# A change to a kernel

A Trainium2 kernel in Tile. Each change is traced through the code before it is run; then its result is given, and at the end why.

## The inputs

From the reference program:

~~~python
kernel_name = 'mk_sandwich_d2_jaxref_r8_4a3301'
~~~

The reference program's inputs, by name, type and shape:

~~~text
L0_attn_x: float32 [2, 1024, 128]
L0_attn_Wq: float32 [512, 128]
L0_attn_Wk: float32 [512, 128]
L0_attn_Wv: float32 [1024, 128]
L0_ffn_gate_w: float32 [8, 128]
L0_ffn_w1: float32 [8, 128, 128]
L0_ffn_b1: float32 [8, 128]
L0_ffn_w2: float32 [8, 128, 128]
L0_ffn_b2: float32 [8, 128]
L0_ffn_w3: float32 [8, 128, 128]
L0_ffn_b3: float32 [8, 128]
L0_ffn_sw1: float32 [256, 128]
L0_ffn_sw2: float32 [256, 128]
L0_ffn_sw3: float32 [128, 256]
L1_attn_Wq: float32 [128, 128]
L1_attn_bq: float32 [128]
L1_attn_Wk: float32 [128, 128]
L1_attn_bk: float32 [128]
L1_attn_Wv: float32 [128, 128]
L1_attn_bv: float32 [128]
L1_attn_Wo: float32 [128, 128]
L1_attn_bo: float32 [128]
L1_ffn_wqkv: float32 [2, 128, 1536]
L1_ffn_q_scale: float32 [2, 64]
L1_ffn_k_scale: float32 [2, 64]
L1_ffn_wo: float32 [2, 512, 128]
L1_ffn_ln_g: float32 [2, 128]
L1_ffn_ln_b: float32 [2, 128]
L1_ffn_w1: float32 [2, 128, 682]
L1_ffn_b1: float32 [2, 682]
L1_ffn_w2: float32 [2, 341, 128]
L1_ffn_b2: float32 [2, 128]
~~~

## The kernel

This version passes the check below. Parts that the changes do not touch are left out, as marked.

~~~python
from contextlib import ExitStack
from itertools import chain
import numpy as np
import concourse.bass as bass
import concourse.tile as tile
from concourse import mybir
from concourse._compat import with_exitstack
F32 = mybir.dt.float32
F32R = mybir.dt.float32r
F16 = mybir.dt.float16
BF16 = mybir.dt.bfloat16
I32 = mybir.dt.int32
AF = mybir.ActivationFunctionType
ALU = mybir.AluOpType
AX = mybir.AxisListType
PSUM = bass.MemoryType.PSUM
ENGINES = [getattr(mybir.EngineType, n) for n in ("PE", "DVE", "Activation", "Pool")]
B, N, D = 2, 1024, 128
NT = N // 128
# ... lines 20 to 23 left out
class Core:
    def __init__(self, tc, A):
        self.tc, self.nc, self.A = tc, tc.nc, A
        self.last = {}
        self.side = []
    def pool(self, name, bufs, side, **kw):
        return self.tc.tile_pool(name=name, bufs=bufs, side=side, reuse_waits="tile", **kw)
    def psum(self, name, bufs):
        return self.tc.tile_pool(name=name, bufs=bufs, space=PSUM, reuse_waits="tile")
    def f(self, ap):
        return ap.bitcast(F32)
    def mm3(self, out, lh, ll, rh, rl, start=True, stop=True, **kw):
        mm = self.nc.tensor.matmul
        mm(out, lh, rh, start=start, stop=False, **kw)
        mm(out, lh, rl, start=False, stop=False, **kw)
        mm(out, ll, rh, start=False, stop=stop, **kw)
# ... lines 40 to 47 left out
        for _ in range(3):
# ... lines 49 to 52 left out
    def exp_tables(self, after=None):
# ... lines 54 to 57 left out
    def ln_stats(self, pool, src, T=NT, newton=False):
        nc = self.nc
        st = pool.tile([128, T, 6], F32, name="ln_st")
# ... lines 61 to 84 left out
    def ln_to(self, pool, dst, src, mv, rstd, scalar=False):
        if scalar:
            T = len(dst)
# ... lines 88 to 124 left out
    def ln_steps(self, pool, dst, src, per=2):
        nc, T = self.nc, len(dst)
        st = pool.tile([128, T, 6], F32, name="ln_st")
# ... lines 128 to 146 left out
    def add_ln_steps(self, pool, X, src, T, t0, per=2):
# ... lines 148 to 150 left out
    def transposed_steps(self, ps_pool, xn, c, hi, lo, copy=None):
        s = slice(512 * c, 512 * c + 512)
        ps = self.transposed(ps_pool, xn, c)
# ... lines 154 to 160 left out
    def add_ln(self, pool, X, src, T=NT, t0=0, y=None, scalar=False):
# ... lines 162 to 171 left out
        ps = ps_pool.tile([128, 512], F32, name="sm")
# ... lines 173 to 183 left out
def phase1(k, X):
    nc, A = k.nc, k.A
    H, R = 8, 64
    QSCALE = 16.0
    MSCALE = 64.0
    with ExitStack() as es:
        pool = lambda name, bufs: es.enter_context(k.pool(name, bufs, "left"))
        wp = pool("p1w", 1)
        xp = pool("p1x", 1)
        x2 = pool("p1y", 2)
        qp = pool("p1q", 2)
        pp = pool("p1p", 2)
# ... lines 196 to 208 left out
        V = [[wp.tile([128, NT, 2, D + 1], F16, name=f"V{i}{n}") for n in "hl"] for i in range(2)]
# ... lines 210 to 214 left out
        S = {}
        def tokens(b):
            xn = tp.tile([128, NT, D], F32, name="xn")
            xTh, xTl = x2.tile([128, N], F16, name="xTh"), x2.tile([128, N], F16, name="xTl")
            for c in range(2):
                src = X[:, NT * b + 4 * c : NT * b + 4 * c + 4, :]
                dst = [xn[:, 4 * c + t, :] for t in range(4)]
# ... lines 222 to 226 left out
                hi, _ = k.split_r(xTh[:, s], xTl[:, s], k.transposed(ps_sm, xn, c))
# ... lines 228 to 231 left out
        def project(pair, which):
            b, a = pair // 4, pair % 4
            xTh, xTl = S["x", b]
# ... lines 235 to 240 left out
            hi, lo = qp.tile([128, N], F16, name=n + "h"), qp.tile([128, N], F16, name=n + "l")
            S[n, pair] = hi, lo
            scaled(hi, lo, flat(ps), QSCALE / VSCALE)
        def values_of(pair, c):
            b, a = pair // 4, pair % 4
            xTh, xTl = S["x", b]
# ... lines 247 to 255 left out
        rows = (slice(0, 64), slice(64, 128))
        def maxima(n):
            u, i = n // 8, n % 8
            pair, t, c = u // 2, 4 * (u % 2) + i // 2, i % 2
# ... lines 260 to 280 left out
        def scores(n):
            u, j = n // 8, n % 8
            pair, c = u // 2, u % 2
            (qh, ql), (kh, kl), m = S["q", pair], S["k", pair], S["m", u]
            ks, qs = slice(128 * j, 128 * j + 128), slice(512 * c, 512 * c + 512)
            st = big()
# ... lines 287 to 293 left out
            hl = pp.tile([128, 2, 2, 512], F16, name="hl", bufs=18)
            nc.scalar.copy(hl[:, 0], p)
            S["lo"] = nc.gpsimd.tensor_tensor(hl[:, 1], p, hl[:, 0], ALU.subtract)
            S["p", n] = hl
        def values(n):
            u, i = n // 8, n % 8
            pair, c, e = u // 2, u % 2, i % 2
# ... lines 301 to 304 left out
            for j in range(NT):
                hl = S["p", 8 * u + j]
                k.mm3(po, hl[:, 0, e, ts], hl[:, 1, e, ts], vh[:, j, e, :], vl[:, j, e, :], start=j == 0, stop=j == NT - 1)
        def accumulate(n):
            u, i = n // 8, n % 8
            pair, c, e = u // 2, u % 2, i % 2
            b, h, t = pair // 4, 2 * (pair % 4) + e, 4 * c + i // 2
            po = S.pop(("u", n))
# ... lines 313 to 325 left out
        steps = B * H // 2 * 16
# ... lines 327 to 331 left out
        for _ in tokens(0):
# ... lines 333 to 342 left out
        done = 0
        ahead = 12
        lag = 9
# ... lines 346 to 383 left out
def phase2(k, X):
    nc, A = k.nc, k.A
    E = 8
    with ExitStack() as es:
# ... lines 388 to 394 left out
        work = lambda: gp.tile([128, NT, 128], F32, name="work")
# ... lines 396 to 400 left out
        W = {}
# ... lines 402 to 409 left out
        S = {}
        def tokens(b, xp):
# ... lines 412 to 416 left out
            xTh = xp.tile([128, N], F32R, name="xTh")
            xTl = xp.tile([128, N], F32R, name="xTl")
# ... lines 419 to 427 left out
        def gates(b, xp):
# ... lines 429 to 434 left out
            bc = lambda ap: ap.unsqueeze(2).to_broadcast([128, NT, E])
# ... lines 436 to 447 left out
            other = sc.unsqueeze(2).to_broadcast([128, NT, E, E])
            nc.vector.tensor_tensor(cmp, other, mine, ALU.is_gt)
            nc.vector.tensor_tensor(c2, other, mine, ALU.is_equal)
            yield
            nc.vector.tensor_tensor(c2, c2, k.tri.unsqueeze(1).to_broadcast([128, NT, E, E]), ALU.mult)
            nc.vector.tensor_tensor(cmp, cmp, c2, ALU.add)
            rank = gp.tile([128, NT, E], F32, name="rank")
            nc.vector.tensor_reduce(rank, cmp, AX.X, ALU.add)
            rows = work()
            nc.gpsimd.memset(rows, 0.0)
            for o in (0, 32):
                nc.vector.tensor_scalar(rows[:, :, o : o + E], rank, 1.5, None, ALU.is_lt)
            nc.vector.tensor_tensor(rows[:, :, 64 : 64 + E], sc, rows[:, :, 0:E], ALU.mult)
            yield
            rT = xp.tile([128, N], F32R, name="rT")
            sT = gp.tile([128, N], F32, name="sT")
            for c in range(2):
                s = slice(512 * c, 512 * c + 512)
                ps = k.transposed(ps_sm, rows, c)
                nc.scalar.copy(rT[0:64, s], ps[0:64, :])
                nc.scalar.copy(sT[64 : 64 + E, s], ps[64 : 64 + E, :])
                yield
            sd = dp.tile([E, N], F32, name="sd")
# ... lines 471 to 475 left out
        def biases():
# ... lines 477 to 480 left out
            nc.vector.tensor_tensor(b3r[32:64, :], b3n[32:64, :], k.f(b3r[32:64, :]), ALU.subtract)
            bc = lambda ap, d: ap.unsqueeze(d).to_broadcast([128, E, D])
            nc.vector.tensor_tensor(b3s, bc(k.f(b3r), 1), bc(k.bsel, 2), ALU.mult)
        sw3 = sp.tile([128, 2, D], F32, name="sw3")
        nc.sync.dma_start(sw3, A["t_sw"][:, 4:6, :])
        for n in ("sw", "w1", "w3"):
            yield from load(sp, n, 4 if n == "sw" else E, work(), nc.gpsimd)
# ... lines 488 to 494 left out
        ps_big = es.enter_context(k.psum("p2b", 3))
        xp = pool("p2z", 2)
        vp = pool("p2v", 2)
        op = pool("p2o", 2)
        wp = pool("p2w", 1)
        x1 = pool("p2y", 1)
        w2 = wp.tile([128, E, D], F32, name="w2")
        nc.sync.dma_start(w2, A["t_w2"])
        def outs(b):
            S[b] += (xp.tile([128, N], F32, name="yT"),)
        wl = lambda n, i: (W[n][0][:, i, :], W[n][1][:, i, :])
        def product(ps, w, hi, lo, start=True):
            for c in range(2):
                s = slice(512 * c, 512 * c + 512)
                k.mm3(ps[:, c, :], *w, hi[:, s], lo[:, s], start=start)
        def tile_of(name, dt=F32, **kw):
            return vp.tile([128, N], dt, name=name, **kw)
        def fetch(b, e):
            if e >= 0:
                sb = tile_of("sb")
                S["dma"] = nc.sync.dma_start(sb, S[b][4][e, :].partition_broadcast(128))
                S["s", b, e] = sb
        def stage_a(b, e):
            xT, xTh, xTl = S[b][:3]
            if e < 0:
                S["x", b, e] = xTh, xTl
                return
            xs = tile_of("xs")
            nc.vector.tensor_tensor(xs, xT, S.pop(("s", b, e)), ALU.mult)
            xh, xl = tile_of("xh", F32R, bufs=3), tile_of("xl", F32R, bufs=3)
            nc.scalar.copy(xh, xs)
            S["xl"] = nc.gpsimd.tensor_tensor(xl, xs, k.f(xh), ALU.subtract)
            S["x", b, e] = xh, xl
        def stage_b(b, e):
            xh, xl = S.pop(("x", b, e))
            p1, p3 = big(), big()
            h = tile_of("h", bufs=3)
            x3 = tile_of("x3")
            if e < 0:
                product(p1, wl("sw", e + 2), xh, xl)
                S["silu"] = nc.scalar.activation(x3, flat(p1), AF.Silu)
                product(p3, wl("sw", e + 4), xh, xl)
                nc.vector.tensor_tensor(h, flat(p3), x3, ALU.mult)
            else:
                product(p1, wl("w1", e), xh, xl)
                S["silu"] = silu = nc.scalar.activation(h, flat(p1), AF.Silu, bias=b1(e))
                if (b, e) == units[-1]:
# ... lines 542 to 545 left out
                product(p3, wl("w3", e), xh, xl, start=False)
            if e >= 0:
                nc.scalar.copy(x3, flat(p3))
            S["h", b, e] = h, x3
        def stage_c(b, e):
            h, x3 = S.pop(("h", b, e))
# ... lines 552 to 556 left out
            if e == -2:
                nc.scalar.copy(yT, flat(p2))
                return
            if e < 0:
                nc.vector.tensor_tensor(yT, flat(p2), yT, ALU.add)
                return
            y = op.tile([128, N], F32, name="y")
            S["mult"] = nc.vector.scalar_tensor_tensor(y, flat(p2), b2(e), x3, ALU.add, ALU.mult)
            (nc.gpsimd if e % 2 else nc.vector).tensor_tensor(yT, yT, y, ALU.add)
        def finish(b):
            yT = S[b][5]
            for c in range(2):
# ... lines 569 to 572 left out
                k.add_ln(xp, X, lambda t: ps[:, t, :], 4, NT * b + 4 * c)
        units = [(b, e) for b in range(B) for e in range(-2, E)]
        n = len(units)
        ahead = chain(tokens(1, x1), gates(1, x1))
        for i in range(-2, n + 3):
            if 0 <= i < n:
                if units[i][1] == -2:
                    outs(units[i][0])
                stage_b(*units[i])
            if 0 <= i - 1 < n:
                stage_c(*units[i - 1])
            if i + 2 < n:
                stage_a(*units[i + 2])
            if 0 <= i + 4 < n:
                fetch(*units[i + 4])
            if i == 2:
                for f in k.later:
                    f(xp)
                k.later.clear()
            if i >= 2:
                next(ahead, 0)
                next(ahead, 0)
            for b in range(B):
                if i - 2 == units.index((b, E - 1)):
                    finish(b)
            if i >= 13:
                k.tick(S["silu"], S["dma"], S["xl"], S["mult"])
                k.tick(S["silu"], S["dma"], S["xl"], S["mult"])
def phase3(k, X):
    nc, A = k.nc, k.A
    G, HD = 4, 8
    with ExitStack() as es:
        pool = lambda name, bufs: es.enter_context(k.pool(name, bufs, "left"))
        cp = pool("p3c", 1)
        xp = pool("p3x", 1)
        ps_sm = k.ps_sm
        work = lambda: xp.tile([128, NT, D], F32, name="work")
        causal = cp.tile([128, 2, 128], BF16, name="causal")
# ... lines 611 to 621 stand in the diff
        bvo = cp.tile([128, 2, D], F32, name="bvo")
        for i, n in enumerate(("bv", "bo")):
# ... lines 624 to 633 stand in the diff
            wqk[n] = h, l
            yield
        wvo = {}
        for n in "vo":
            w = work()[:, 0, :]
            nc.sync.dma_start(w, A["L1_attn_W" + n])
            h = cp.tile([128, D], F32R, name=f"w{n}h")
            l = cp.tile([128, D], F32R, name=f"w{n}l")
            k.split_r(h, l, w)
            wvo[n] = h, l
            yield
        S = {}
        def tokens(b):
            Xb = X[:, NT * b : NT * b + NT, :]
            mv, rstd = k.ln_stats(xp, lambda t: Xb[:, t, :])
            yield
            xn = work()
            xTh = xp.tile([128, N], F32R, name="xTh")
            xTl = xp.tile([128, N], F32R, name="xTl")
            S["x", b] = xTh, xTl
            for c in range(2):
                for t in range(4 * c, 4 * c + 4):
                    k.ln_apply(xn[:, t, :], Xb[:, t, :], mv, rstd, t)
                yield
                ps = k.transposed(ps_sm, xn, c)
                s = slice(512 * c, 512 * c + 512)
                k.split_r(xTh[:, s], xTl[:, s], ps)
                yield
        yield from tokens(0)
        yield "main"
        wp = pool("p3w", 1)
        pp = pool("p3p", 4)
# ... lines 666 to 690 stand in the diff
                ps = ps_sm.tile([128, 4, D], F32, name="sm")
                for i in range(4):
                    ts = slice(512 * c + 128 * i, 512 * c + 128 * i + 128)
                    k.mm3(ps[:, i, :], xTh[:, ts], xTl[:, ts], *wvo["v"])
# ... lines 695 to 782 stand in the diff
            c, j = order[n % 12]
# ... lines 784 to 803 stand in the diff
                S["ot", n] = ot
        def outputs(n):
            if ("ot", n) not in S:
                return
            ot = S.pop(("ot", n))
            u, c = n // 12, order[n % 12][0]
# ... lines 810 to 816 stand in the diff
            nc.vector.tensor_tensor(dst, ps[:, :, :, 0:HD], ri.unsqueeze(3).to_broadcast([128, 4, 4, HD]), ALU.mult)
            if g == G - 1:
                ends.append(finish(b, c))
        ends = []
        def finish(b, c):
            yield
            oh = op.tile([128, 512], F32R, name="oh", bufs=1)
# ... lines 824 to 830 stand in the diff
            nc.vector.tensor_tensor(ps, ps, bvo[:, 1, :].unsqueeze(1).to_broadcast([128, 4, D]), ALU.add)
# ... lines 832 to 872 stand in the diff
    WS = 256.0
    with ExitStack() as es:
        pool = lambda name, bufs: es.enter_context(k.pool(name, bufs, "right"))
        cp = pool("p4c", 1)
        ps_sm = k.ps_sm
        mask = cp.tile([128, 2, 128], BF16, name="mask")
        nc.gpsimd.dma_start(mask, A["c_mask"])
        mask0 = cp.tile([128, 2, 128], BF16, name="mask0")
        nc.gpsimd.dma_start(mask0, A["c_mask0"])
        identb = cp.tile([128, 128], BF16, name="identb")
        nc.gpsimd.tensor_copy(identb, k.ident)
        pick = cp.tile([128, H, 128], F16, name="pick")
        nc.sync.dma_start(pick, A["c_pick4"])
        fac = cp.tile([128, NT], F32, name="fac")
        nc.sync.dma_start(fac, A["c_fac"])
        sh = cp.tile([128, 2, 128], F32, name="sh")
        nc.sync.dma_start(sh, A["c_shift"])
        yield
        Z = [cp.tile([128, 4, 256], F16, name=f"Z{i}") for i in range(2)]
        mz = [cp.tile([128, 128], F16, name=f"mz{i}") for i in range(2)]
        mTs = [cp.tile([128, 128], F16, name=f"mT{i}") for i in range(3)]
        for m in mTs:
            nc.sync.dma_start(m, A["c_rows4"][int(m is mTs[2])])
        for i in range(2):
            nc.sync.dma_start(Z[i], A["c_none"])
            nc.sync.dma_start(mz[i], A["c_none"][:, 0, 0:128])
        F = [cp.tile([128, NT, D], F32, name="F0")]
        yield
        def normalize(b):
            x = [X[:, NT * b + t, :] for t in range(NT)]
            yield from k.ln_steps(cp, [F[b][:, t, :] for t in range(NT)], lambda t: x[t])
        W = {}
        def weights(l, own, work):
            def split(name, shape, src):
                w = work(shape)
                nc.sync.dma_start(w, src)
                yield
                nc.gpsimd.tensor_scalar(w, w, WS, None, ALU.mult)
                yield
                h, lo = own.tile(shape, F16, name=name + "h"), own.tile(shape, F16, name=name + "l")
                nc.scalar.copy(h, w)
                yield
                nc.gpsimd.tensor_tensor(lo, w, h, ALU.subtract)
                return h, lo
            wq = yield from split("wq", [128, 1024], A["L1_ffn_wqkv"][l][:, 0:1024])
            qs = own.tile([128, 2, 2, HD], F32, name="qs")
            nc.sync.dma_start(qs, A["t_qks"][l].partition_broadcast(128))
            tab = own.tile([128, 4, NT, HD], F32, name="tab")
# ... lines 921 to 927 left out
            for j in range(4):
                yield
                nc.gpsimd.tensor_tensor(tab[:, j], tab[:, j], qs[:, j // 2, j % 2, :].unsqueeze(1).to_broadcast([128, NT, HD]), ALU.mult)
# ... lines 931 to 934 left out
            nc.gpsimd.tensor_scalar(col[:, 0:3], col[:, 0:3], WS, None, ALU.mult)
            W[l] = *wq, wo, *w1, w2, col, tab, *wv
        S = {}
        xc = [[cp.tile([128, 1], F16, name=f"xc{b}{n}") for n in "hl"] for b in range(B)]
        late_half = slice(64, 128)
        places = [ps_sm]
        def stage_x(l, b, c):
            hTh = cp.tile([128, 512], F16, name="hTh", bufs=2)
            hTl = cp.tile([128, 512], F16, name="hTl", bufs=2)
# ... lines 944 to 946 left out
            for h, x in zip((hTh, hTl), xc[b]):
                nc.scalar.copy(h[late_half, 0:1], x[late_half] if c else k.zero[late_half])
# ... lines 949 to 951 left out
        def work0(shape):
            t = k.acc.rearrange("p t d -> p (t d)")
            n = int(np.prod(shape[1:]))
            return t[:, :n] if len(shape) == 2 else t[:, :n].rearrange("p (a d) -> p a d", d=D)
        yield from normalize(0)
        yield from weights(0, cp, work0)
# ... lines 958 to 961 left out
        wp = pool("p4w", 1)
        F.append(wp.tile([128, NT, D], F32, name="F1"))
        sp = pool("p4s", 2)
        ps = [es.enter_context(k.psum(f"p4{n}", b)) for n, b in zip("xyz", (3, 3, 1))]
        turn = [6]
        def bank(kind=None):
            turn[0] = (turn[0] + 1) % 7
            return ps[turn[0] // 3].tile([128, 512], F32, name="b1")
        class FromBank:
            tile = staticmethod(lambda shape, dt, name: bank())
        def from_bank(shape, dt):
            t = bank()
            if dt == F16:
                t = t.bitcast(F16)
            return t[:, :shape[1]]
        from_sm = lambda shape, dt: ps_sm.tile(shape, dt, name="sm")
# ... lines 978 to 983 left out
        RV = 6
        RK = 5
        K, V, Vs = [None] * RK, [None] * RV, [None] * RV
        for i in reversed(range(RV)):
            if i < RK:
                K[i] = wp.tile([128, H, 192], F16, name=f"K{i}")
            V[i] = wp.tile([128, H, HD + 1], F32, name=f"V{i}")
            Vs[i] = wp.tile([128, H, HD + 1], F32, name=f"Vs{i}")
        xm = [wp.tile([128, 64], F32, name=f"xm{b}") for b in range(B)]
# ... lines 993 to 995 left out
        engine = lambda n, i: ENG[n] if SPAN[0] <= i < SPAN[1] else EDGE.get(n, ENG[n])
        eng = lambda n, i=8: {"a": nc.scalar, "d": nc.vector, "p": nc.gpsimd}[engine(n, i)]
        def cpy(n, dst, src, i=8):
            (nc.scalar.copy if engine(n, i) == "a" else eng(n, i).tensor_copy)(dst, src)
        keep = k.tc.keep_in_program_order
        heads = lambda ap: ap.rearrange("p (h d) -> p h d", d=HD)
        where = lambda i: (i // 16, i // 8 % 2, i % 8)
        pair = lambda ap: ap.rearrange("p (a e) d -> p a (e d)", e=2)
# ... lines 1004 to 1007 left out
        def stage_a(i):
            l, b, t = where(i)
            wqh, wql, tab = W[l][0], W[l][1], W[l][7]
            hTh, hTl = S["h", l, b, t // 4]
            ts = slice(128 * (t % 4), 128 * (t % 4) + 128)
            rot = ep.tile([128, 2, H, HD], F32, name="rot", bufs=3)
            t2 = ep.tile([128, 2, H, HD], F32, name="t2")
            sq = sq_place
            for j in range(2):
                pj = bank("a")
                js = slice(512 * j, 512 * j + 512)
                k.mm3(pj, hTh[:, ts], hTl[:, ts], wqh[:, js], wql[:, js])
                pv = heads(pj)
                nc.scalar.activation(sq[:, j], pv, AF.Square)
                bc = lambda ap, m: ap.unsqueeze(1).to_broadcast([128, H, m])
                nc.vector.tensor_tensor(rot[:, j], pv, bc(tab[:, 2 * j, t, :], HD), ALU.mult)
                halves = lambda ap: ap.rearrange("p h (e d) -> p h e d", e=2)
                sin = tab[:, 2 * j + 1, t, :].rearrange("p (e d) -> p e d", e=2).unsqueeze(1).to_broadcast([128, H, 2, 32])
                nc.vector.tensor_tensor(halves(t2[:, j]), halves(pv)[:, :, ::-1, :], sin, ALU.mult)
            S["a", i] = rot, t2, sq
        def stage_a1(i):
            rot, t2, sq = S.pop(("a", i))
            for j in (1, 0):
                eng("ra" if j else "rb", i).tensor_tensor(rot[:, j], rot[:, j], t2[:, j], ALU.add)
# ... lines 1032 to 1035 left out
        def stage_a2(i):
# ... lines 1037 to 1040 left out
            exp = nc.scalar.activation(y, z, AF.Exp, scale=-0.5)
# ... lines 1042 to 1094 left out
        def stage_c(i):
# ... lines 1096 to 1102 left out
            for a in range(4):
                for w in range(2):
                    for e, pg in enumerate(pgs):
                        r = slice(64 * e, 64 * e + 64)
                        nc.tensor.matmul(
# ... lines 1108 to 1112 left out
                            tile_position=(64 * e, 64 * w),
# ... lines 1114 to 1117 left out
            if t < NT - 1:
                dst = K[(i + 1) % RK][:, :, 0:64]
# ... lines 1120 to 1129 left out
        def stage_d(i):
# ... lines 1131 to 1134 left out
            for g in range(2):
                st = bank("d").rearrange("p (h w n) -> p h w n", h=4, w=2)
# ... lines 1137 to 1146 left out
        def stage_e(i):
# ... lines 1148 to 1150 left out
            for g in range(2):
                po = bank("e")[:, : 4 * (HD + 1)].rearrange("p (h d) -> p h d", d=HD + 1)
                for j in range(4):
                    for w in range(2):
                        nc.tensor.matmul(
# ... lines 1156 to 1160 left out
                            tile_position=(0, 64 * w),
# ... lines 1162 to 1182 left out
        def stage_g(l, b, t0, T, last):
# ... lines 1184 to 1218 left out
            nc.scalar.activation(hg, ps[:, :n], AF.Identity, scale=col[:, 7:8], bias=col[:, 8:9])
            gh = sp.tile([128, 512], F16, name="gh", bufs=1)[:, :n]
            gl = sp.tile([128, 512], F16, name="gl", bufs=1)[:, :n]
            nc.scalar.activation(gh, ps[:, :n], AF.Identity, scale=col[:, 7:8], bias=col[:, 8:9])
            (nc.vector if last else eng("gl")).tensor_tensor(gl, hg, gh, ALU.subtract)
            yield
            ges = []
            for i in range(3):
                pg = bank("g")[:, :n]
                k.mm3(pg, w1h[:, 3 + i, :], w1l[:, 3 + i, :], gh, gl)
                ge = sp.tile([128, 512], F32, name="ge", bufs=3)[:, :n]
                gelu = nc.scalar.activation(ge, pg, AF.Gelu, bias=col[:, 3 + i : 4 + i], scale=1 / WS)
                k.chain("tables", [gelu.ins])
                ges.append(ge)
            k.exp_tables(gelu)
            yield
            for i, u in enumerate(ges):
                pa = bank("g")[:, :n]
                k.mm3(pa, w1h[:, i, :], w1l[:, i, :], gh, gl)
                nc.vector.scalar_tensor_tensor(u, pa, col[:, i : i + 1], u, ALU.add, ALU.mult)
# ... lines 1239 to 1245 left out
            nc.scalar.activation(yT, py, AF.Identity, bias=col[:, 6:7], scale=1 / WS)
# ... lines 1247 to 1250 left out
            nc.vector.tensor_tensor(F[b][:, g, :], x[:, g, :], ps, ALU.add)
            if l == 1:
# ... lines 1253 to 1259 left out
                nc.vector.tensor_tensor(F[b][:, g, :], F[b][:, g, :], X[:, NT * b + t0 : NT * b + t0 + T, :], ALU.add)
                dst = k.out[b].rearrange("(t p) d -> p t d", p=128)[:, g, :]
                nc.sync.dma_start(dst, F[b][:, g, :])
# ... lines 1263 to 1268 left out
        def advance():
            gens[:] = [g for g in gens if k.in_line(next, g, 0) is None]
        def later(steps):
            while True:
                with ExitStack() as after:
                    for ins in (k.last["tables"], S["kl"].ins, S["kd"].ins):
                        after.enter_context(k.tc.issue_after(ins))
                    if next(steps, steps) is steps:
# ... lines 1277 to 1279 left out
        while i < 32 + late[-1] or gens:
            if i == 2:
                gens.append(normalize(1))
            if i == 3:
                own = es.enter_context(k.pool("p4v", 1, "right"))
            if i == 7:
                gens.append(later(weights(1, own, lambda shape: own.tile(shape, F32, name=f"w{shape[1]}"))))
            for step in ("b0", "a2", "b2", "c2", "a", "e1", "d", "x", "a1", "gated", "f", "start", "c", "gated", "e", "b1"):
                if step == "gated":
                    advance()
                elif step == "start":
                    n = i - late[-1]
                    if n in ENDS:
                        l, b, t = where(n)
                        T = n - ([-1] + ENDS)[ENDS.index(n)]
                        gens.append(stage_g(l, b, t - T + 1, T, n >= LAST))
# ... lines 1296 to 1299 left out
                else:
                    j = names.index(step)
# ... lines 1302 to 1305 left out
def tile_kernel(ctx: ExitStack, tc: tile.TileContext, A, out, first=1, last=4):
    nc = tc.nc
    k = Core(tc, A)
    const = ctx.enter_context(tc.tile_pool(name="const", bufs=1))
    X = const.tile([128, B * NT, D], F32, name="X")
    tokens = lambda t: A["L0_attn_x"].rearrange("b (t p) d -> p (b t) d", p=128)[:, t, :]
    for c in range(2):
        t = slice(4 * c, 4 * c + 4)
        nc.sync.dma_start(X[:, t, :], tokens(t))
    k.ident = const.tile([128, 128], F32, name="ident")
    nc.sync.dma_start(k.ident, A["c_ident"])
    k.ident16 = const.tile([128, 128], F16, name="ident16")
    nc.vector.tensor_copy(k.ident16, k.ident)
# ... lines 1319 to 1322 left out
    k.one = const.tile([128, 1], F32, name="one")
# ... lines 1324 to 1327 left out
    k.ps_sm = ctx.enter_context(tc.tile_pool(name="ps_sm", bufs=1, space=PSUM))
    def rest(eng):
        t = slice(NT, B * NT)
        eng.dma_start(X[:, t, :], tokens(t))
        eng.dma_start(k.tri, A["c_tri"])
        eng.dma_start(k.bsel, A["c_bsel"])
# ... lines 1334 to 1339 left out
    gens = [f(k, X) for f in (phase1, phase2, phase3, phase4)[first - 1 : last]]
# ... lines 1341 to 1344 left out
    for i, g in enumerate(gens):
        while not ready[i]:
            prepare(i)
        def tick(*after):
            with ExitStack() as es:
                for ins in after:
                    es.enter_context(tc.issue_after(ins.ins))
                prepare(i + 1)
        k.tick = tick
        for _ in g:
            pass
    if k.later:
        with k.pool("rest", 1, "left") as pool:
            for f in k.later:
                f(pool)
    for b in () if last == 4 else range(B):
        nc.sync.dma_start(out[b].rearrange("(t p) d -> p t d", p=128), X[:, NT * b : NT * b + NT, :])
def consts():
    c = {}
    c["c_ident"] = np.eye(128, dtype=np.float32)
    sel = np.zeros((128, 8, 128), np.float32)
    bsel = np.zeros((128, 8), np.float32)
    for e in range(8):
        sel[[e, 32 + e], e, :] = 1
        bsel[[e, 32 + e], e] = 1
    c["c_sel"], c["c_bsel"] = sel, bsel
    tri = np.tril(np.ones((8, 8), np.float32), -1)
    c["c_tri"] = np.ascontiguousarray(np.broadcast_to(tri, (128, 8, 8)))
# ... lines 1373 to 1379 stand in the diff
            for i in range(3):
                p = np.float16(rest)
# ... lines 1382 to 1397 stand in the diff
    ok = (j >= q % 64) & (j <= q % 64 + 64)
    ok0 = ok & ((q >= 64) | (j >= 64))
    for n, o in (("c_mask", ok), ("c_mask0", ok0)):
        m = np.where(o, np.float32(0), np.float32(NEG))
        c[n] = np.ascontiguousarray(np.stack([m, m.T], 1))
    away = np.zeros((128, 128), np.float32)
    away[64:] = np.where(ok[:64], 0, -AWAY)
    away[8, :64] = -AWAY
    pick = away[:, None, :] + np.eye(128, 8, dtype=np.float32)[:, :, None]
    c["c_pick4"] = np.ascontiguousarray(pick.astype(np.float16))
    c["c_none"] = np.zeros((128, 4, 256), np.float16)
    r4 = np.zeros((2, 128, 128), np.float32)
    r4[:, 64 + np.arange(128) % 64, np.arange(128)] = AWAY
    r4[1, 8, :64] = AWAY
    c["c_rows4"] = r4.astype(np.float16)
    sh = np.zeros((128, 2, 128), np.float32)
    sh[np.arange(127), 0, np.arange(1, 128)] = 1
    sh[127, 1, 0] = 1
    c["c_shift"] = sh
    half = np.arange(0, 64, 2, dtype=np.float32)
    inv = np.float32(1.0) / np.float32(10000.0) ** (half / np.float32(64))
    fr = np.arange(N, dtype=np.float32)[:, None] * inv[None, :]
    fr = np.concatenate([fr, fr], 1).astype(np.float64)
    base = np.concatenate([half, half]).astype(np.float64)
    base = (base + 25.6) / 89.6
    power = (np.arange(N) - 512) / 32.0
    mid = (np.arange(NT) * 128 + 32 - 512) / 32.0
    ex = np.rint(np.log2(base)[None, :] * mid[:, None])
    rel = base[None, :] ** power[:, None] * np.repeat(2.0 ** -ex, 128, 0)
    sign = np.where(np.arange(64) < 32, -1.0, 1.0)[None, :]
    tabs = [8 * np.cos(fr) * rel, 8 * np.sin(fr) * sign * rel, np.cos(fr) / rel, np.sin(fr) * sign / rel]
    c["c_rope"] = np.stack(tabs).astype(np.float32)
    step = np.ones((NT, 64))
    step[:-1] = 2.0 ** (ex[1:] - ex[:-1])
    c["c_fac"] = np.ascontiguousarray(np.concatenate([step, step], 1).T.astype(np.float32))
    return c
def layouts(inputs):
    a = {n: np.asarray(v) for n, v in inputs.items()}
    c = {}
    for n in ("w1", "w2", "w3"):
        c["t_" + n] = a["L0_ffn_" + n].transpose(2, 0, 1)
    sw1, sw2 = (a["L0_ffn_" + n].reshape(2, 128, 128).transpose(2, 0, 1) for n in ("sw1", "sw2"))
    sw3 = a["L0_ffn_sw3"].reshape(128, 2, 128).transpose(2, 1, 0)
    c["t_sw"] = np.concatenate([sw1, sw2, sw3], 1)
# ... lines 1442 to 1451 stand in the diff
    c["t_f2"] = pad(a["L1_ffn_w2"].transpose(0, 2, 1)).reshape(2, 128, 3, 128).transpose(0, 3, 2, 1)
    col = pad(a["L1_ffn_b1"].reshape(2, 2, 341)).reshape(2, 6, 128)
    col = np.concatenate([col, np.stack([a["L1_ffn_" + n] for n in ("b2", "ln_g", "ln_b")], 1)], 1)
    c["t_col4"] = col.transpose(0, 2, 1)
    qk = np.stack([a["L1_ffn_q_scale"], a["L1_ffn_k_scale"]], 1)
    c["t_qks"] = np.stack([qk, np.roll(qk, 32, 2)], 2)
    c["t_gb"] = np.concatenate([a["L0_ffn_" + n] for n in ("gate_w", "b1", "b2", "b3")], 0).T
    return {n: np.ascontiguousarray(v) for n, v in c.items()}
def kernel(**inputs):
    import concourse.bacc as bacc
    from concourse.bass_utils import run_bass_kernel_spmd
    nc = bacc.Bacc("TRN2", target_bir_lowering=False, num_devices=1)
    arrays, aps = {}, {}
    for name, a in {**inputs, **layouts(inputs), **consts()}.items():
        a = np.ascontiguousarray(a)
        arrays["in_" + name] = a
        aps[name] = nc.dram_tensor("in_" + name, a.shape, mybir.dt.from_np(a.dtype), kind="ExternalInput").ap()
    out = nc.dram_tensor("out_0", (B, N, D), F32, kind="ExternalOutput").ap()
    with tile.TileContext(nc, schedule_with_timeline_sim=True) as tc:
        tile_kernel(tc, aps, out)
    r = run_bass_kernel_spmd(nc, [arrays], core_ids=[0])
    return r.results[0]["out_0"]
~~~

## The check

Each version is built for the chip and then run in the instruction-level simulator with its race detector on. The run must end, and the outputs must be finite and agree with the reference within bounds. A version can fail by a data race, a semaphore race, a deadlock, NaN or inf, wrong values, a read of memory that it has not written, or a refusal by the build. The simulator fills memory that was never written with NaN and refuses most reads of bytes that still belong to an earlier tile. Tile gives a tile its slot at its first write; tiles of one tag take their slots in the order in which the code first writes them, while other ready work may be reordered; a deadlock over slots is found when the kernel is built. The race detector takes semaphore waits and drains, with what follows from them, as order. Queue order serves between TensorE's matmuls and transposes, except in the row-tile case below; on another engine it does not order a compute instruction's write after an earlier compute instruction's read, whatever the distance. It also counts as data races, when nothing orders them, two engines on one PSUM bank and 32-partition quadrant, reads included; two matmuls from different row tiles of one tiling mode into one bank and quadrant; and two Pool instructions in which different Q7 cores both read or both write the same 16 partitions, the cores being counted from each operand's start partition. A wait on an engine's compute instruction covers its earlier compute instructions. Most reads of SBUF or PSUM bytes last written under another tensor's name are refused, padding included.

## Change 1, to the kernel above

~~~diff
--- before.py
+++ after.py
@@ -611,11 +611,11 @@
         nc.gpsimd.dma_start(causal, A["c_causal"])
         identb = cp.tile([128, 128], BF16, name="identb")
         nc.vector.tensor_copy(identb, k.ident)
-        pick = cp.tile([128, 4], F32, name="pick")
-        nc.sync.dma_start(pick, A["c_pick3"])
-        both = cp.tile([128, G * (HD + 1)], F32, name="both")
-        nc.sync.dma_start(both, A["c_both3"])
-        bias = cp.tile([96, 2, G], F32, name="bias")
+        low = cp.tile([128, 2], F32, name="low")
+        nc.sync.dma_start(low, A["c_low3"])
+        heads = cp.tile([128, G * (HD + 1)], F32, name="heads")
+        nc.sync.dma_start(heads, A["c_heads3"])
+        bias = cp.tile([128, 2, G], F32, name="bias")
         nc.sync.dma_start(bias, A["t_bqk3"])
         scale = HD**-0.5
         nc.vector.tensor_scalar(bias[:, 0, :], bias[:, 0, :], scale, None, ALU.mult)
@@ -624,10 +624,10 @@
             nc.sync.dma_start(bvo[:, i, :], A["L1_attn_" + n].partition_broadcast(128))
         wqk = {}
         for i, n in enumerate("qk"):
-            w = work().rearrange("p t d -> p (t d)")[:, : G * 96].rearrange("p (g m) -> p g m", g=G)
+            w = work().rearrange("p t d -> p (t d)")[:, : G * 128].rearrange("p (g m) -> p g m", g=G)
             nc.sync.dma_start(w, A["t_wqk3"][:, i])
-            h = cp.tile([128, G, 96], F32R, name=n + "wh")
-            l = cp.tile([128, G, 96], F32R, name=n + "wl")
+            h = cp.tile([128, G, 128], F32R, name=n + "wh")
+            l = cp.tile([128, G, 128], F32R, name=n + "wl")
             if n == "q":
                 nc.vector.tensor_scalar(w, w, scale, None, ALU.mult)
             k.split_r(h, l, w)
@@ -666,25 +666,23 @@
         op = pool("p3r", 2)
         qp = pool("p3q", 3)
         vp = pool("p3v", 1)
-        pz = es.enter_context(k.psum("p3z", 3))
-        pb = es.enter_context(k.psum("p3b", 3))
+        pz = es.enter_context(k.psum("p3z", 1))
+        pb = es.enter_context(k.psum("p3b", 2))
         ps_u = es.enter_context(k.psum("p3u", 1))
         turn = [0, 0]
-        def bank():
+        def pair():
             turn[0] += 1
-            other = turn[0] * 3 % 6 < 3 and not turn[1]
-            return pz.tile([128, 512], F32, name="bankz") if other else pb.tile([128, 512], F32, name="bank")
-        of = (vp, wp)
-        V = [of[i].tile([128, NT, 16, HD + 1], F32, name=f"V{i}") for i in range(2)]
-        V16 = [of[i].tile([128, NT, 16, 32], F16, name=f"W{i}") for i in range(2)]
-        mx = wp.tile([128, G, NT, 32], F16, name="mx")
-        nc.sync.dma_start(mx, A["c_mx3"])
+            if turn[0] % 3 == 1 and not turn[1]:
+                return pz.tile([128, 2, 512], F32, name="pairz")
+            return pb.tile([128, 2, 512], F32, name="pair")
+        V = [p.tile([128, NT, 16, 32], F32, name=f"V{i}") for i, p in enumerate((vp, wp))]
+        mx = [wp.tile([128, NT, 128], F16, name=f"mx{i}") for i in range(2)]
         mx2 = wp.tile([128, 2, 4, 4], F16, name="mx2")
         ao = [k.acc, wp.tile([128, NT, D], F32, name="ao")]
         for i in range(2):
+            nc.gpsimd.memset(mx[i], 0.0)
+            nc.gpsimd.memset(V[i][:, :, :, HD:32], 0.0)
             nc.gpsimd.memset(V[i][:, :, :, HD : HD + 1], 1.0)
-            nc.gpsimd.memset(V16[i][:, :, :, HD:32], 0.0)
-            nc.gpsimd.memset(V16[i][:, :, :, HD : HD + 1], 1.0)
         def values_of(b):
             xTh, xTl = S["x", b]
             for c in range(2):
@@ -695,88 +693,77 @@
                 for i in range(4):
                     hd = lambda ap: ap.rearrange("p (h d) -> p h d", d=HD)
                     nc.vector.tensor_tensor(V[b][:, 4 * c + i, :, 0:HD], hd(ps[:, i, :]), hd(bvo[:, 0, :]), ALU.add)
-                v, h = V[b][:, 4 * c : 4 * c + 4, :, 0:HD], V16[b][:, 4 * c : 4 * c + 4]
-                nc.scalar.copy(h[:, :, :, 0:HD], v)
-                nc.gpsimd.tensor_tensor(h[:, :, :, HD + 1 : 2 * HD + 1], v, h[:, :, :, 0:HD], ALU.subtract)
                 yield
         def make(u, n):
             b, g = u // G, u % G
             xTh, xTl = S["x", b]
             wh, wl = wqk[n]
             i = 0 if n == "q" else 1
-            stk = qp.tile([128, N], F16, name=n + "st", bufs=3 if n == "q" else 1)
-            S["dma"] = nc.sync.dma_start(stk[96:128, :], A["c_rows3"][i, g])
-            bc = bias[:, i, g : g + 1]
-            lo = slice(32, 64) if n == "q" else slice(64, 96)
+            ps = pair()
             for c in range(2):
                 s = slice(512 * c, 512 * c + 512)
-                ps = bank()
-                k.mm3(ps[:96, :], wh[:, g, :], wl[:, g, :], xTh[:, s], xTl[:, s])
-                nc.scalar.activation(stk[:96, s], ps[:96, :], AF.Identity, bias=bc)
-                nc.vector.scalar_tensor_tensor(stk[lo, s], ps[lo, :], bc[lo, :], stk[lo, s], ALU.add, ALU.subtract)
-            if n == "k":
-                kz = qp.tile([128, 4, N], F16, name="kz")
-                for a in range(4):
-                    if u and a < 2:
-                        S["kz"] = nc.gpsimd.tensor_scalar(kz[:, a, :], stk, pick[:, a : a + 1], None, ALU.mult)
-                    else:
-                        nc.vector.tensor_scalar(kz[:, a, :], stk, pick[:, a : a + 1], None, ALU.mult)
-                stk = kz
+                k.mm3(ps[:, c, :], wh[:, g, :], wl[:, g, :], xTh[:, s], xTl[:, s])
+            t = qp.tile([128, N], F32, name="t", bufs=2)
+            nc.scalar.activation(t, ps.rearrange("p c n -> p (c n)"), AF.Identity, bias=bias[:, i, g : g + 1])
+            hi = qp.tile([128, N], F16, name="hi", bufs=1)
+            stk = qp.tile([128, N], F16, name=n + "st")
+            eng = nc.gpsimd if u else nc.vector
+            eng.tensor_scalar(hi, t, low[:, i : i + 1], None, ALU.mult)
+            S["stk"] = eng.tensor_tensor(stk, t, hi, ALU.subtract)
+            for a in range(4):
+                S["dma"] = nc.sync.dma_start(stk[32 * a + 24 : 32 * a + 32, :], A["c_rows3"][i, g, a])
             S[n, u] = stk
-        units = []
-        for t in range(NT):
-            for e in range(t // 4 + 1):
-                m = {1: 4, 2: 2}.get(t + 1 - 4 * e, 1)
-                units += [(t, e, a, m) for a in range(0, 4, m)]
+        row = lambda a: slice(32 * a, 32 * a + 32)
+        def products(l, r, w, mask=None, at=0):
+            for a0 in (0, 2) if w > 256 else (0,):
+                ps = pair()
+                for c in range(1 if w > 256 else 2):
+                    for e in range(2):
+                        a = a0 + 2 * c + e
+                        nc.tensor.matmul(
+                            ps[:, e, w * c : w * c + w], l[row(a), :], r[row(a), :], start=True, stop=mask is None,
+                            tile_position=(32 * a, 0),
+                        )
+                    for e in range(2 if mask is not None else 0):
+                        o = w * c + at
+                        nc.tensor.matmul(ps[:, e, o : o + 128], identb, mask, start=False, stop=True)
+                if w > 256:
+                    yield slice(a0, a0 + 2), ps[:, :, :w]
+                else:
+                    yield None, ps[:, :, : 2 * w].rearrange("p e (c n) -> p e c n", c=2)
+        units = [(t, e) for t in range(NT) for e in range(t // 4 + 1)]
         def max_pass(u, i):
-            t, e, a0, m = units[i]
+            t, e = units[i]
             n = 128 * min(4, t + 1 - 4 * e)
-            ps = bank().rearrange("p (a n) -> p a n", a=m)
-            q0, kz = S["q", u], S["k", u]
-            diag = e == t // 4
-            for a in range(m):
-                nc.tensor.matmul(
-                    ps[:, a, :n], q0[:, 128 * t : 128 * t + 128], kz[:, a0 + a, 512 * e : 512 * e + n], start=True, stop=not diag
-                )
-                if diag:
-                    nc.tensor.matmul(ps[:, a, n - 128 : n], identb, causal[:, 0, :], start=False, stop=True)
-            if e == 0:
-                out = mx[:, u % G, t, :].rearrange("p (a r) -> p a r", r=8)[:, a0 : a0 + m, 6]
-            else:
-                out = mx2[:, u % 2, t - 4, a0 : a0 + m]
-            S["max"] = nc.vector.tensor_reduce(out, ps[:, :, :n], AX.X, ALU.max, negate=True)
+            q0, kst = S["q", u], S["k", u]
+            mask = causal[:, 0, :] if e == t // 4 else None
+            out = mx2[:, u % 2, t - 4, :] if e else mx[u % 2][:, t, 30::32]
+            for a, ps in products(q0[:, 128 * t : 128 * t + 128], kst[:, 512 * e : 512 * e + n], n, mask, n - 128):
+                dst = out[:, a] if a is not None else out.rearrange("p (c e) -> p e c", e=2)
+                S["max"] = nc.vector.tensor_reduce(dst, ps, AX.X, ALU.max, negate=True)
         def max_rows(u, c):
             if c:
-                m = mx[:, u % G, 4:8, :].rearrange("p t (a r) -> p t a r", r=8)[:, :, :, 6]
+                m = mx[u % 2][:, 4:8, 30::32]
                 nc.vector.tensor_tensor(m, m, mx2[:, u % 2, :, :], ALU.min)
-            ps = bank()
-            for t in range(4 * c, 4 * c + 4):
-                s = slice(128 * (t % 4), 128 * (t % 4) + 128)
-                nc.tensor.matmul(ps[96:128, s], mx[:, u % G, t, :], k.ident16, start=True, stop=True, tile_position=(0, 96))
-            nc.scalar.copy(S["q", u][96:128, 512 * c : 512 * c + 512], ps[96:128, :])
+            ps = pair()[:, 0, :]
+            q = S["q", u][:, 512 * c : 512 * c + 512]
+            nc.tensor.matmul(ps, k.ident16, q, start=True, stop=False)
+            for i in range(4):
+                nc.tensor.matmul(ps[:, 128 * i : 128 * i + 128], mx[u % 2][:, 4 * c + i, :], k.ident16, start=False, stop=i == 3)
+            nc.scalar.copy(q, ps)
         order = [(0, j) for j in range(4)] + [(1, j) for j in range(8)]
         def scores(n):
             u = n // 12
             c, j = order[n % 12]
-            q1, kz = S["q", u], S["k", u]
+            q1, kst = S["q", u], S["k", u]
             s = max(512 * c, 128 * j)
             w = 512 * c + 512 - s
-            diag = j >= 4 * c
             pt = pp.tile([128, 4, 512], F32, name="pt")
-            m = {128: 4, 256: 2}.get(w, 1)
-            for a0 in range(0, 4, m):
-                st = bank().rearrange("p (a n) -> p a n", a=m)
-                for a in range(m):
-                    nc.tensor.matmul(st[:, a, :w], kz[:, a0 + a, 128 * j : 128 * j + 128], q1[:, s : s + w], start=True, stop=not diag)
-                    if diag:
-                        nc.tensor.matmul(st[:, a, :128], identb, causal[:, 1, :], start=False, stop=True)
-                S["exp"] = nc.scalar.activation(pt[:, a0 : a0 + m, :w], st[:, :, :w], AF.Exp)
-            hl = None
-            if n % 2 == 0:
-                hl = pp.tile([128, 2, 4, 512], F16, name="hl", bufs=2)
-                nc.scalar.copy(hl[:, 0, :, :w], pt[:, :, :w])
-                nc.gpsimd.tensor_tensor(hl[:, 1, :, :w], pt[:, :, :w], hl[:, 0, :, :w], ALU.subtract)
-            S["p", n] = pt, hl, s, w
+            mask = causal[:, 1, :] if j >= 4 * c else None
+            for a, ps in products(kst[:, 128 * j : 128 * j + 128], q1[:, s : s + w], w, mask):
+                dst = pt[:, a, :w] if a is not None else pt.rearrange("p (c e) n -> p e c n", e=2)[:, :, :, :w]
+                S["exp"] = nc.scalar.activation(dst, ps, AF.Exp)
+            S["p", n] = pt, s, w
         def values(n):
             u = n // 12
             b, g = u // G, u % G
@@ -784,20 +771,16 @@
             if j == 0:
                 S["o"] = ps_u.tile([128, 512], F32, name="pu")
             po = S["o"]
-            pt, hl, s, w = S.pop(("p", n))
-            parts = [(V[b], lambda a: pt[:, a, :w])]
-            if hl is not None:
-                parts = [(V16[b], lambda a, i=i: hl[:, i, a, :w]) for i in (1, 0)]
-            for i, (v, of_head) in enumerate(parts):
-                for a in reversed(range(4)):
-                    nc.tensor.matmul(
-                        po[32 * a : 32 * a + v.shape[3], s - 512 * c : 512],
-                        v[:, j, 4 * g + a, :],
-                        of_head(a),
-                        start=j == 0 and i == 0,
-                        stop=j == 4 * c + 3 and i == len(parts) - 1,
-                        tile_position=(0, 32 * a),
-                    )
+            pt, s, w = S.pop(("p", n))
+            for a in reversed(range(4)):
+                nc.tensor.matmul(
+                    po[32 * a : 32 * a + 32, s - 512 * c : 512],
+                    V[b][:, j, 4 * g + a, :],
+                    pt[:, a, :w],
+                    start=j == 0,
+                    stop=j == 4 * c + 3,
+                    tile_position=(0, 32 * a),
+                )
             if j == 4 * c + 3:
                 ot = op.tile([128, 512], F32, name="ot")
                 nc.scalar.copy(ot, po)
@@ -810,7 +793,7 @@
             b, g = u // G, u % G
             ps = ps_sm.tile([128, 4, 4, HD + 1], F32, name="sm")
             for i in range(4):
-                nc.tensor.matmul(ps[:, i, :, :], ot[:, 128 * i : 128 * i + 128], both, start=True, stop=True)
+                nc.tensor.matmul(ps[:, i, :, :], ot[:, 128 * i : 128 * i + 128], heads, start=True, stop=True)
             ri = op.tile([128, 4, 4], F32, name="ri")
             nc.vector.reciprocal(ri, ps[:, :, :, HD])
             dst = ao[b][:, 4 * c : 4 * c + 4, 32 * g : 32 * g + 32].rearrange("p t (a d) -> p t a d", d=HD)
@@ -824,7 +807,7 @@
             ol = op.tile([128, 512], F32R, name="ol", bufs=1)
             k.split_r(oh, ol, k.transposed(ps_sm, ao[b], c))
             yield
-            ps = bank().rearrange("p (t d) -> p t d", d=D)
+            ps = pair()[:, 0, :].rearrange("p (t d) -> p t d", d=D)
             for i in range(4):
                 ts = slice(128 * i, 128 * i + 128)
                 k.mm3(ps[:, i, :], oh[:, ts], ol[:, ts], *wvo["o"])
@@ -832,41 +815,38 @@
             k.add_ln(op, X, lambda t: ps[:, t, :], 4, NT * b + 4 * c, y=ps, scalar=b * c == 1)
         groups = B * G
         steps = groups * 12
-        todo = [(u, i) for u in range(groups) for i in range(len(units))]
-        half = [t for t, *_ in units].index(4) - 1
-        ahead = 12
+        half = [t for t, _ in units].index(4) - 1
+        ahead, lag = 10, 2
         for n in "qk":
             make(0, n)
-        done = 0
         later = chain(tokens(1), values_of(1))
         put = lambda f, *args: k.in_line(f, *args, line="line3")
         rows = []
-        for m in range(-ahead, steps + 8):
+        for m in range(-ahead, steps + lag + 4):
             if m == -ahead + 3:
                 list(values_of(0))
             if m >= 18:
                 next(later, 0)
-            turn[1] = int(m >= steps - 14)
+            turn[1] = int(m >= steps - 8)
             if 0 <= m < steps:
                 put(scores, m)
-            u = m + ahead
             for unit in rows:
                 put(max_rows, *unit)
-            rows = [(u // 12 - 1, 1)] if u % 12 == 0 and 12 <= u < steps + 12 else []
-            if 0 <= m - 4 < steps:
-                put(values, m - 4)
-            while done < len(todo) and done < (u + 1) * len(units) / 12:
-                put(max_pass, *todo[done])
-                done += 1
-                if todo[done - 1][1] == half:
-                    rows.append((todo[done - 1][0], 0))
-            if u % 12 in (3, 5) and u // 12 + 1 < groups:
-                put(make, u // 12 + 1, "q" if u % 12 == 3 else "k")
+            rows = []
+            if 0 <= m - lag < steps:
+                put(values, m - lag)
+            u, i = (m + ahead) // 12, (m + ahead) % 12
+            if u < groups:
+                put(max_pass, u, i)
+                if i in (half, 11):
+                    rows.append((u, int(i == 11)))
+                if i in (3, 5) and u + 1 < groups:
+                    put(make, u + 1, "q" if i == 3 else "k")
             ends[:] = [e for e in ends if put(next, e, 0) is None]
-            if 0 <= m - 5 < steps:
-                put(outputs, m - 5)
+            if 0 <= m - lag - 1 < steps:
+                put(outputs, m - lag - 1)
             if m >= 54:
-                k.tick(S["exp"], S["max"], S["dma"], S["kz"])
+                k.tick(S["exp"], S["max"], S["dma"], S["stk"])
 def phase4(k, X):
     nc, A = k.nc, k.A
     H, HD, HID = 8, 64, 341
@@ -1373,7 +1353,6 @@
     tok = np.arange(N)
     slopes = (np.float32(2.0) ** np.float32(-0.5)) ** np.arange(1, 17, dtype=np.float32)
     rows = np.zeros((2, 4, 4, 8, N), np.float16)
-    mx = np.zeros((128, 4, NT, 4, 8), np.float16)
     for g in range(4):
         for a in range(4):
             rest = np.float64(slopes[4 * g + a]) * 64
@@ -1382,16 +1361,14 @@
                 rest -= np.float64(p)
                 rows[0, g, a, 2 * i], rows[0, g, a, 2 * i + 1] = -2.0 * (tok // 128), p
                 rows[1, g, a, 2 * i], rows[1, g, a, 2 * i + 1] = p, tok / 64.0
-                mx[:, g, :, a, 2 * i], mx[:, g, :, a, 2 * i + 1] = -2.0 * np.arange(NT), p
             rows[1, g, a, 6] = 1
-    c["c_rows3"] = rows.reshape(2, 4, 32, N)
-    c["c_mx3"] = mx.reshape(128, 4, NT, 32)
-    c["c_pick3"] = (np.arange(128)[:, None] // 8 % 4 == np.arange(4)).astype(np.float32)
-    both = np.zeros((128, 4, 9), np.float32)
+    c["c_rows3"] = rows
+    part = np.arange(128) % 32 // 8
+    c["c_low3"] = np.stack([part == 1, part == 2], 1).astype(np.float32)
+    heads = np.zeros((128, 4, 9), np.float32)
     for a in range(4):
-        both[32 * a + np.arange(9), a, np.arange(9)] = 1
-        both[32 * a + 9 + np.arange(8), a, np.arange(8)] = 1
-    c["c_both3"] = both.reshape(128, 36)
+        heads[32 * a + np.arange(9), a, np.arange(9)] = 1
+    c["c_heads3"] = heads.reshape(128, 36)
     up = np.where(np.arange(128)[None, :] > np.arange(128)[:, None], np.float32(NEG), np.float32(0))
     c["c_causal"] = np.ascontiguousarray(np.stack([up, up.T], 1))
     q, j = np.arange(128)[:, None], np.arange(128)[None, :]
@@ -1442,10 +1419,11 @@
     wqk = np.stack([a["L0_attn_" + n].reshape(512, 128) for n in ("Wq", "Wk")])
     c["t_wqk"] = wqk.transpose(2, 0, 1)
     c["t_wv"] = a["L0_attn_Wv"].reshape(8, 128, 128).transpose(2, 0, 1)
-    w = np.stack([a["L1_attn_" + n].reshape(128, 4, 1, 32) for n in ("Wq", "Wk")], 1)
-    c["t_wqk3"] = np.repeat(w, 3, 3).reshape(128, 2, 4, 96)
-    w = np.stack([a["L1_attn_" + n].reshape(4, 32) for n in ("bq", "bk")])
-    c["t_bqk3"] = np.concatenate([w, w, w], 2).transpose(2, 0, 1)
+    three = lambda v: np.concatenate([v, v, v, np.zeros_like(v)], -1)
+    w = np.stack([a["L1_attn_" + n].reshape(128, 4, 4, 8) for n in ("Wq", "Wk")], 1)
+    c["t_wqk3"] = three(w).reshape(128, 2, 4, 128)
+    w = np.stack([a["L1_attn_" + n].reshape(4, 4, 8) for n in ("bq", "bk")])
+    c["t_bqk3"] = three(w).reshape(2, 4, 128).transpose(2, 0, 1)
     pad = lambda v: np.concatenate([v, np.zeros((*v.shape[:-1], 384 - v.shape[-1]), v.dtype)], -1)
     w1 = a["L1_ffn_w1"].reshape(2, 128, 2, 341)
     c["t_f1"] = pad(w1).reshape(2, 128, 6, 128)
~~~

### Trace

1. The diff in order.
   - Constants: `pick`/`both` become `low` [128,2] and `heads` [128,36]; `bias` grows to 128 partitions.
   - `wh`/`wl` grow from 96 to 128 columns per group.
   - PSUM: single-bank tags become `pairz` (1 x 2 banks) and `pair` (2 x 2 banks).
   - `V` becomes [128,8,16,32] F32; `V16` goes; `mx` becomes two [128,8,128] F16 tiles.
   - `make` builds one stacked F16 tile with heads in 32-row blocks; `kz` goes.
   - `products` is new: K=32 row tiles at `(32 * a, 0)`.
   - `max_pass`, `max_rows`, `scores` and `values` are rewritten; `hl` goes.
   - Loop: `ahead, lag = 10, 2`, and the tail is `steps + lag + 4`.
   - Host: `c_rows3`, `c_low3`, `c_heads3`, `t_wqk3`, `t_bqk3`.

2. Host layouts. `three` turns [...,4,8] into [...,4,32], so column 32a+8p+d holds copy p of head a, and p=3 is zero. `t_wqk3` is (128,2,4,128) and `t_bqk3` is (128,2,4), which fit `w` and `bias`. `c_rows3[i, g, a]` is (8,1024), which fits `stk[32 * a + 24 : 32 * a + 32, :]`. `c_low3` flags part 1 for q and part 2 for k.

3. `make` arithmetic. `hi` is F16(t) where flagged and 0 elsewhere; `stk = t - hi` is therefore the residue where flagged and F16(t) elsewhere. q holds (high, low, high) and k holds (high, high, low). The 32-row product gives high·high + low·high + high·low plus the position rows. Scale reaches both `w` and `bias[:, 0, :]`. Rows 24 to 31 are written as zeros first and then by four DMAs; Tile orders that overwrite. The Pool operations touch SBUF only and start at partition 0, so each core keeps its own partitions.

4. Banks. `pz` 1x2, `pb` 2x2, `ps_u` 1 and `ps_sm` 1 make 8, all the Trainium skill's PSUM page gives. One `pair` is 4 KiB per partition, and each matmul output (at most 512 fp32) stays in one bank `e`.

5. Do different row tiles meet in one bank? With `w > 256`, each `a0` takes a new pair: a=0 goes to bank 0 and a=1 to bank 1; a=2 and a=3 get the next pair. No meeting there. A reused pair waits for its reader, which waited for the earlier matmuls.

6. With `w <= 256` one pair serves four heads: a=0 and a=2 both write bank 0. The issue order for w=128 is: a=0 to bank 0, a=1 to bank 1, then `identb` mask to bank 0, mask to bank 1, then a=2 to bank 0 at column 128, a=3 to bank 1. The mask matmul uses all 128 rows, so it shares row groups with both a=0 and a=2 and is not a row tile of their mode. Queue order therefore runs from a=0 to the mask and from the mask to a=2.

7. That holds only if a mask is always present at w at most 256. In `max_pass`, a unit without a mask has e=0 with t at least 4, hence n=512. In `scores`, no mask means c=1 and j<4, hence s=512 and w=512. Every narrow case is diagonal and masked, so no direct pair of row tiles occurs.

8. Accumulation bits. The PSUM page says a starting matmul clears bits over the whole bank, not data. Group c=0 has already received its mask when a=2 starts with `start=True`; its data stay. The c=1 mask then adds at `w + at`, whose bits a=2 has set. Mask columns are n-128 in the maximum pass and 0 in the scores, which are the diagonal block in each orientation.

9. Shapes of the readers. `[p,e,c,n]` reduces into `out.rearrange("p (c e) -> p e c")`, index a=2c+e, matching the writer. `30::32` names 30, 62, 94 and 126: four heads. The wide case writes `out[:, a]`, two heads. `pt` uses the same split.

10. `max_rows` adds -max into q row 32a+30. That row of q is 0 in `c_rows3` and of k is 1, so the score loses its maximum. The identity matmul starts all 512 columns; the four `mx` matmuls accumulate with `start=False`. Other columns of `mx` are zero from the memset. F16 q passes through the identity unchanged. In place: c=0 rewrites columns 0 to 511 after units t=0..3, and later units read q columns from 512.

11. Timing by hand. There are 12 units, and `half` = 4-1 = 3. For u=0, unit i runs at m=i-10; `max_rows(0,0)` runs at m=-6 and `max_rows(0,1)` at m=2. `scores(0)` is at m=0 and the first c=1 score at m=4. The middle case u=4 gives m=42 and 50 against 48 and 52. The last, u=7, gives 78 and 86 against 84 and 88. Each rewrite is traced before its score.

12. Does tokens(1) overwrite `xTh` before `make(3, "k")`? That call is at m+10=29, m=19. tokens(1) starts at m=18: statistics; m=19: `xTh` named but not written; m=20: first `split_r` write. The read is traced one trip earlier, so the slot wait has an earlier reader. `make(4, "q")` is at m=29, after tokens(1) ends.

13. Slots. q of u is last read at m=12u+11; `make(u+3, "q")` comes at 12u+17, so three buffers do not block. `values` lags two, and `pt` has four.

14. `V` columns 8 to 31 get 0.0 and column 8 then 1.0, before `values_of` fills 0 to 7. All 32 output partitions of each column tile are written, so `po` has no unwritten partition when `ot` copies it; `heads` picks 9 of each 32.

15. Tail. The last `outputs(95)` is at m=98. `finish` then needs three `next` calls, m=99, 100 and 101; the range ends at 102, exclusive, so the third is reached. `finish(0,1)` appears at m=50 and is done at m=53, before the first tick at m=54 can prepare writes to `k.acc`.

16. Space. In KiB, `qp` goes from 32 to 22, `hl` frees 16, `V` goes from about 25 to 32, `mx` adds 2 and weights 2: a net fall. The early `cp` growth of 2 KiB beside phase 2 cannot be summed from the printed lines.

17. No fault was found. The riskiest new access is a=2 writing the bank a=0 wrote, closed by `nc.tensor.matmul(ps[:, e, o : o + 128], identb, mask, start=False, stop=True)` between them. The forecast is a pass, with that transitive order and the 2 KiB as remaining doubts.

Verdict before the run: it passes the check (chance of passing: 79 in 100).

### Result

The version failed with a data race.

~~~text
PsumBankConflict: PSUM bank conflict (core 0): PE WRITE(pair_7994) and the earlier PE WRITE(pair_7994) both use PSUM bank 5, partitions 0-31, and nothing orders them: the earlier instruction is PE instruction #9822 and engine PE is only synchronized with PE instructions through #9816. PSUM collision: two Tensor Engine matmuls from different row tiles (stationary operands at SBUF partitions 0 and 64, tiling mode 32x128) write the same PSUM bank quadrant (partitions 0-127 and 0-127) without ordering. The PE array runs different row tiles of one tiling mode concurrently; on trn2 this is NRT error 1004 (PSUM_COLLISION) at 4 or more fp32 columns per matmul and silently wrong sums at 1-2 columns.
Prior Instruction I-7995 :  PE Matmult wait:S[DMAHW7_49]>=96 out=[dt.float32@pair_7994_set:[[1024, 128], [1, 128]]] in=[dt.float16@kst_7987_set:[[1024, 32], [1, 128]], dt.float16@qst_7970_set:[[1024, 32], [1, 128]]] start_tensor_calc=True stop_tensor_calc=False tile_size=(32, 128) tile_position=(0, 0) ldweights=False 
Current Instruction I-7999 :  PE Matmult wait:S[DMAHW1_49]>=112 out=[dt.float32@pair_7994_set+128:[[1024, 128], [1, 128]]] in=[dt.float16@kst_7987_set+65536:[[1024, 32], [1, 128]], dt.float16@qst_7970_set+65536:[[1024, 32], [1, 128]]] start_tensor_calc=True stop_tensor_calc=False tile_size=(32, 128) tile_position=(64, 0) ldweights=False 
~~~

## Trying a fix

The message names two matmuls into `pair_7994`, bank 5: I-7995, row tile 0 at column 0, and I-7999, row tile 64 at column 128. PE #9822 is the earlier one, and PE is synchronized only through #9816. In `products`, `w` = 128 takes one pair, so `c` = 0, `e` = 0 gives a=0 and `c` = 1, `e` = 0 gives a=2 in the same bank. Step 6 saw this meeting and let the `identb` matmul order it, but queue order does not serve across row tiles of one tiling mode. The new `range(1 if w > 256 else 2)` line sets it off; a=1 and a=3 share bank 1 likewise, also at 256 and in `scores`. A repair needs one row tile per bank until a reader has finished. `products` serves both callers, and its wide form already does that.

~~~diff
--- before.py
+++ after.py
@@ -716,20 +716,15 @@
         row = lambda a: slice(32 * a, 32 * a + 32)
         def products(l, r, w, mask=None, at=0):
-            for a0 in (0, 2) if w > 256 else (0,):
+            for a0 in (0, 2):
                 ps = pair()
-                for c in range(1 if w > 256 else 2):
-                    for e in range(2):
-                        a = a0 + 2 * c + e
-                        nc.tensor.matmul(
-                            ps[:, e, w * c : w * c + w], l[row(a), :], r[row(a), :], start=True, stop=mask is None,
-                            tile_position=(32 * a, 0),
-                        )
-                    for e in range(2 if mask is not None else 0):
-                        o = w * c + at
-                        nc.tensor.matmul(ps[:, e, o : o + 128], identb, mask, start=False, stop=True)
-                if w > 256:
-                    yield slice(a0, a0 + 2), ps[:, :, :w]
-                else:
-                    yield None, ps[:, :, : 2 * w].rearrange("p e (c n) -> p e c n", c=2)
+                for e in range(2):
+                    a = a0 + e
+                    nc.tensor.matmul(
+                        ps[:, e, :w], l[row(a), :], r[row(a), :], start=True, stop=mask is None,
+                        tile_position=(32 * a, 0),
+                    )
+                for e in range(2 if mask is not None else 0):
+                    nc.tensor.matmul(ps[:, e, at : at + 128], identb, mask, start=False, stop=True)
+                yield slice(a0, a0 + 2), ps[:, :, :w]
         units = [(t, e) for t in range(NT) for e in range(t // 4 + 1)]
         def max_pass(u, i):
~~~

Each bank of a pair now takes one row tile and its mask, and the slot is rewritten only after its reader, which waited for those matmuls. Both readers already accept the slice and its two heads. Bank count and SBUF stay the same. Narrow blocks take twice as many pair slots, in the order read, so a slot deadlock is unlikely. The main risk is a later fault that this early stop hid; a pass is more likely. Chance of passing: 82 in 100.

The patched version passed the check.

The run confirms that one row tile per bank is enough for the check; the patched version was not run on a chip. The try says that a repair needs this until a reader has finished, which is stricter than the rule: two row tiles may use one bank if a semaphore wait or a drain orders the later after the earlier. The patch cures the fault, since a later row tile reaches a bank only after a reader has finished. It gives up the four-head pair of the narrow blocks, which now take two pairs and two reader instructions each. The `a is not None` tests in `max_pass` and `scores` are now always true.

## Why change 1 failed

Before the change these products used all 128 rows, with the heads parted by `pick` in `kz`, so no row tiles stood here.

On a chip the outcome is unclear. The Trainium skill's PSUM page measured two row tiles of one mode in one bank and quadrant raising 1004 at 4 or more columns, while its TensorE page says that matmuls complete in order. The case with a full-array matmul between them was not run.

The trace in hindsight. Step 6 is wrong: "Queue order therefore runs from a=0 to the mask and from the mask to a=2." It found the exact pair, then assumed that a full-row matmul between two row tiles passes order from one to the other. The check's text excepts row tiles of one tiling mode from queue order and otherwise accepts semaphore waits and drains; nothing printed lets a matmul stand in for either. The PSUM page leaves this synchronization to software.

Step 7 counted the masked narrow cases correctly, but "no direct pair of row tiles occurs" rests on step 6, since adjacency was never the criterion. Step 17 named this access as the riskiest and closed it with the mask line. The question left unasked was which semaphore separates a = 0 from a = 2 in one `ps`; between the allocation and the `yield` the failing version has none that does so. The wait printed on I-7999, `S[DMAHW1_49]>=112`, does not order it after I-7995.

Step 5 had already given the form that holds, two heads to a pair and a reader before reuse, and the patched version uses it at every width. The space doubt in step 16 did not stop the build.

To carry over. When a change packs matmuls of fewer than 128 rows at different row positions, list every two from different row tiles of one tiling mode that write one PSUM bank and quadrant, and require a semaphore wait or a drain between them, or separate banks. A full-row matmul queued between them is not accepted as that order.
